# A change to a kernel

A Trainium2 kernel in raw Bass. Each change is traced through the code before it is run; then its result is given, and at the end why.

## The inputs

From the reference program:

~~~python
kernel_name = 'mk_seq_postln_d1_jaxref_r8_9aef4d'
~~~

The reference program's inputs, by name, type and shape:

~~~text
L0_attn_x: float32 [2, 2048, 128]
L0_attn_Wq: float32 [128, 512]
L0_attn_Wk: float32 [128, 512]
L0_attn_Wv: float32 [128, 128]
L0_attn_Wb: float32 [128, 4]
L0_attn_Wg: float32 [128, 128]
L0_attn_Wo: float32 [128, 128]
L0_attn_norm_w: float32 [32]
L0_ffn_gate_w: float32 [8, 128]
L0_ffn_w1: float32 [8, 128, 448]
L0_ffn_w2: float32 [8, 448, 128]
L0_ffn_w3: float32 [8, 128, 448]
~~~

## The kernel

This version passes the check below. Parts that the changes do not touch are left out, as marked.

~~~python
from contextlib import ExitStack
import numpy as np
import concourse.bass as bass
from concourse import mybir
F32 = mybir.dt.float32
F32R = mybir.dt.float32r
BF16 = mybir.dt.bfloat16
I32 = mybir.dt.int32
U32 = mybir.dt.uint32
ALU = mybir.AluOpType
ACT = mybir.ActivationFunctionType
AX = mybir.AxisListType
P = 128
B, S, D = 2, 2048, 128
H, DK, DV = 4, 128, 32
E, F, TOPK = 8, 448, 2
CAP = int(S * TOPK / E * 1.25)
FC, FT = F // P, F % P
HID = 2 * FC + 1
NT = B * S // P
NP = NT // B
U = B * H
# ... lines 23 to 25 left out
HALF = CAP // 2
# ... lines 27 to 31 left out
VW = H * DV + H
XW = D + E
# ... lines 34 to 48 stand in the diff
def wait(eng, sem, value):
    if isinstance(value, int) and value <= 0:
        return
    eng.wait_ge(sem, value)
# ... lines 53 to 56 left out
        self.eng, self.sem, self.n, self.off = eng, sem, 0, 0
# ... lines 58 to 70 left out
def bc(ap, axis, n):
    shape = list(ap.shape)
    shape.insert(axis, n)
    return ap.unsqueeze(axis).to_broadcast(shape)
# ... lines 75 to 77 left out
def chunks_of(s):
    i, g = s % 4 - 1, s // 4
    return (i, FC + 1 + i, g) if i >= 0 else (FC, None, g)
# ... lines 81 to 86 left out
def flipped(k):
    return (XB, slice(0, 512)) if k == 0 else (REST, slice(256, 256 + P))
def build(nc, x, xT, WkT, WqT, Wvb, Wg, Wo, norm_w, gateT, w13_in, w2, out):
# ... lines 90 to 96 stand in the diff
    ctx = ExitStack()
    with ctx:
        def sb(name, shape, dt=F32):
            return ctx.enter_context(nc.sbuf_tensor(name, shape, dt))
        def sem(name):
            return ctx.enter_context(nc.semaphore(name))
        ps = ctx.enter_context(nc.psum_tensor("ps", [P, 8, 512], F32))
# ... lines 104 to 111 left out
        pcol = sb("pcol", [P, 1])
        low = sb("low", [P, 1])
# ... lines 114 to 120 stand in the diff
        one = sb("one", [P, 1])
        zeros = sb("zeros", [P, 8 * W])
        ids = sb("ids", [P, NP, B, TOPK])
# ... lines 124 to 129 left out
        wg = sb("wg", [P, H * DV])
# ... lines 131 to 133 left out
        rx = sb("rx", [P, XW])
        nw = sb("nw", [P, 1])
# ... lines 136 to 164 stand in the diff
        x32T = sb("x32T", [P, 2, U, 32])
        x32 = sb("x32", [P, U, 32])
        z64 = sb("z64", [P, U, 32])
        x64 = sb("x64", [P, H, 64])
        z128 = sb("z128", [P, H, 64])
        TT = sb("TT", [P, U, P])
        Zs = sb("Zs", [P, B, H * DV])
        KSt = sb("KSt", [P, B, P])
        R = sb("R", [P, U, DV])
        dT = sb("dT", [P, B, P])
        dl = sb("dl", [P, U, DV])
# ... lines 176 to 207 left out
        w2s = sb("w2s", [P, 2, FC + 1, D])
        xe = sb("xe", [P, 2, CT, W])
        xeTh = sb("xeTh", [P, 2, CAP], F32R)
# ... lines 211 to 216 stand in the diff
        row_f = sb("row_f", [P, CT])
        row = sb("row", [P, 2, CT], U32)
        gs = sb("gs", [P, 2, CT])
        ye = xk[:, 1, 0:2 * CT].rearrange("p (a i) d -> p a i d", a=2)
        rows_l = xTs[:].rearrange("p b (t d) -> p (b t) d", d=D)
# ... lines 222 to 240 left out
        v_out = sem("v_out")
# ... lines 242 to 245 left out
        emptied = {"y": (y_free, 2), "v": (v_out, 1), "kk": (a_out, 2), "gq": (gq_out, 2), "g": (g_out, 1),
                   "kq": (pt_out, 2)}
        den_out = sem("den_out")
        den_st = sem("den_st")
        den_ld = sem("den_ld")
        a_st = sem("a_st")
        ss_ld = sem("ss_ld")
        ab_ld = sem("ab_ld")
# ... lines 254 to 260 stand in the diff
        silu_out = sem("silu_out")
        xh_out = sem("xh_out")
# ... lines 263 to 273 left out
        z128_mm = sem("z128_mm")
# ... lines 275 to 277 left out
        ks_mm = sem("ks_mm")
# ... lines 279 to 330 left out
        def tiles_of(g):
            return slice(LG * g, LG * g + LG)
# ... lines 333 to 335 left out
        def cols(n):
            return slice(n * P, n * P + P)
        @block.sync
        def _(sp):
            part = S // XT_CHUNKS
            def load_xT(k):
                sp.dma_start(xTs[:, :, k * part:(k + 1) * part],
# ... lines 343 to 347 left out
            for dst, src in ((wg, Wg), (wo0, Wo), (gt, gateT)):
                sp.dma_start(dst[:], src[:, :]).then_inc(w_ld, 16)
            for h in range(H):
                sp.dma_start(nw[h * DV:(h + 1) * DV, :], norm_w.rearrange("(d o) -> d o", o=1)).then_inc(w_ld, 16)
            x_rows = x.rearrange("(b t p) d -> p b t d", b=B, p=P)
            def load_xk(k):
                half = slice(k * NP // 2, (k + 1) * NP // 2)
                for b in range(B):
# ... lines 356 to 371 stand in the diff
                sp.dma_start(bd_d[n % 2].rearrange("(b h) t -> h b t", b=B),
                             eb[:, n % 2].rearrange("h (b t) -> h b t", b=B)).then_inc(den_st, 16)
                sp.wait_ge(a_out, 2 * n + 2)
                wait(sp, ab_ld, 16 * n)
# ... lines 376 to 398 stand in the diff
                    load_xk(p // 5)
                at(send_blocks, p)
            xs_n = xs_d[0:ROWS, :].rearrange("(n p i) d -> n p i d", p=P, i=CT)
            def load_weights(e, we):
# ... lines 403 to 406 left out
                sp.dma_start(w2s[:, we, 0:FC], w2[bass.ds(e, 1), 0:FC * P].rearrange("o (c p) d -> p (o c) d", p=P)
                             ).then_inc(w2_ld[we], 16)
                sp.dma_start(w2s[FT:P, we, FC], w2[bass.ds(e, 1), FC * P:F].rearrange("o p d -> p (o d)")
# ... lines 410 to 416 left out
            sp.wait_ge(scat[0], 64 * (NP // 2))
            sp.wait_ge(scat[1], 64 * (NP // 2))
            sp.wait_ge(x1_st[0], 16 * (NP // 2))
            sp.wait_ge(x1_st[1], 16 * (NP // 2))
# ... lines 421 to 429 left out
            for g in range(NT // LG):
                if g % (NP // LG) == 0:
                    sp.wait_ge(y_back[g // (NP // LG)], 16 * CT * E)
# ... lines 433 to 439 left out
        def _(pe):
            mm = nc.tensor.matmul
# ... lines 442 to 448 left out
            def have_x(n):
                pe.wait_ge(xT_ld[n * XT_CHUNKS // NP], 16)
# ... lines 451 to 455 left out
            def setup_rest():
                pe.wait_ge(w_ld, 16 * (4 + H))
                for h in range(H):
                    last = mm(ps[:, ZA, D * h:D * h + D], wqT[:, h, :], wkT[:, h, :], start=True, stop=True)
                last.then_inc(setup_mm, 1)
                pe.wait_ge(consts_dve, 1)
                mm(ps[:, MB, 0:E], avg[:], gt[:], start=True, stop=True).then_inc(setup_mm, 1)
# ... lines 463 to 466 left out
                mm(ps[:, OB, 256:256 + E], woT[:], rx[:, D:XW], start=True, stop=True).then_inc(setup_mm, 1)
            def keys(n, g):
                have_x(n)
                to = free_bank("y", n, g)
                for k in range(2):
                    last = mm(ps[:, to, 256 * k:256 * k + 256].rearrange("p (b t) -> p b t", b=B),
                              Mk[:, 2 * g + k, :], xTs[:, :, cols(n)], start=True, stop=True)
                last.then_inc(fill_mm, 1)
            def values(n):
                to = free_bank("v", n)
                for b in range(B):
                    mm(ps[:, to, P * b:P * b + P], xTs[:, b, cols(n)], wvb[:, 0:H * DV], start=True, stop=True)
                mm(ps[0:H, to, 256:512].rearrange("p (b t) -> p b t", b=B), wvb[:, H * DV:VW], xTs[:, :, cols(n)],
                   start=True, stop=True).then_inc(fill_mm, 1)
# ... lines 481 to 487 stand in the diff
                    pe.wait_ge(setup_act, 2)
                to = free_bank("gq", n, g)
                for k in range(2):
                    last = mm(ps[:, to, 256 * k:256 * k + 256].rearrange("p (b t) -> p b t", b=B),
                              Nq[:, 2 * g + k, :], xTs[:, :, cols(n)], start=True, stop=True)
                last.then_inc(fill_mm, 1)
            def key_query(n, b):
                pe.wait_ge(gq_out, 2 * n + 2)
                to = free_bank("kq", n, b)
                mm(ps[:, to, :], xTs[:, b, cols(n)], gq[:, n % 2, b].rearrange("p h t -> p (h t)"),
                   start=True, stop=True).then_inc(fill_mm, 1)
            def gate_in(n):
                to = free_bank("g", n)
                mm(ps[:, to, 0:2 * P].rearrange("p (b t) -> p b t", b=B), wg[:], xTs[:, :, cols(n)],
                   start=True, stop=True).then_inc(fill_mm, 1)
            def z_32(n):
                pe.wait_ge(xh_out, n + 1)
                wait(pe, t128_out, n)
                apart(pe)
# ... lines 507 to 513 stand in the diff
                pe.wait_ge(z32_out, n + 1)
                apart(pe)
                for u in range(U):
                    for k in range(4):
                        s = slice(32 * k, 32 * k + 32)
                        last = mm(ps[s, LV, 256 + 16 * u:256 + 16 * u + 16], xi[s, n % 2, u, :], z32[s, u, :],
                                  start=True, stop=True)
                last.then_inc(w32_mm, 1)
            def z_64(n):
                pe.wait_ge(x32_out, n + 1)
                apart(pe)
# ... lines 525 to 531 stand in the diff
                pe.wait_ge(z64_out, n + 1)
                apart(pe)
                for u in range(U):
                    for m in range(2):
                        s = slice(64 * m, 64 * m + 32)
                        last = mm(ps[s, LV, 256 + 32 * u:256 + 32 * u + 32], x32[s, u, :], z64[s, u, :],
                                  start=True, stop=True)
                last.then_inc(w64_mm, 1)
            def z_128(n):
                pe.wait_ge(tdiag_out, n + 1)
                pe.wait_ge(t64_out, n + 1)
                apart(pe)
# ... lines 544 to 550 stand in the diff
                pe.wait_ge(z128_out, n + 1)
# ... lines 552 to 554 left out
                for h in range(H):
                    for b in range(B):
                        s = slice(64 * b, 64 * b + 64)
                        last = mm(ps[s, LV, 256 + 64 * h:256 + 64 * h + 64], x64[s, h, :], z128[s, h, :],
                                  start=True, stop=True)
                last.then_inc(w128_mm, 1)
            def state_keys(p):
# ... lines 562 to 566 left out
                apart(pe)
# ... lines 568 to 574 stand in the diff
                for b in range(B):
                    last = nc.tensor.transpose(ps[:, CB, 256 + P * b:256 + P * b + P], KSt[:, b, :], ident[:])
                last.then_inc(tr1_mm, 1)
            def deltas(p):
# ... lines 579 to 581 left out
                for u in range(U):
                    b, h = u // H, u % H
                    last = mm(ps[DV * h:DV * h + DV, CB, P * b:P * b + P], R[:, u, :], TT[:, u, :],
                              start=True, stop=True)
                last.then_inc(dT_mm, 1)
            def turn_deltas(p):
# ... lines 588 to 591 left out
            def state_queries(p):
                wait(pe, orms_out, p)
                apart(pe)
                for b in range(B):
                    for h in range(H):
                        mm(ps[DV * h:DV * h + DV, OB, P * b:P * b + P], Zs[:, b, DV * h:DV * h + DV],
                           gq[:, p % 2, b, h, :], start=(b == 0), stop=False, skip_group_check=True)
            def new_state(p):
                pe.wait_ge(xk_ld[p * 2 // NP], 16 * B)
# ... lines 601 to 610 left out
            def outputs(p):
# ... lines 612 to 619 left out
            def head_sums(p):
                pe.wait_ge(o_out, p + 1)
                mm(ps[:, OB, 256:512], heads[:], osq[:], start=True, stop=True).then_inc(sum_mm, 1)
            def project_x(p):
# ... lines 624 to 627 left out
                for b in range(B):
                    mm(ps[:, MB, XW * b:XW * b + XW], xTs[:, b, cols(p)], rx[:], start=(b == 0), stop=False,
                       skip_group_check=True)
            def project(p):
                pe.wait_ge(og_out, p + 1)
                for b in range(B):
                    last = mm(ps[:, MB, XW * b:XW * b + XW], og[:, P * b:P * b + P], wox[:], start=False, stop=True,
                              skip_group_check=True)
                last.then_inc(proj_mm, 1)
            def count(p):
                if p:
                    mm(ps[:, ZA, 256:256 + B * E], rest[:], M[:, 1 - p % 2].rearrange("p b e -> p (b e)"),
# ... lines 640 to 642 left out
                mm(ps[:, ZA, 256:256 + B * E], tri[:], M[:, p % 2].rearrange("p b e -> p (b e)"),
                   start=False, stop=True, skip_group_check=True).then_inc(cum_mm, 1)
            setup_keys()
            pe.wait_ge(wv_ld, 16)
# ... lines 647 to 680 stand in the diff
                wait(pe, ye_ready, CT * (n - 1))
                for i in range(CT):
                    at, cols = flipped(i // 4)
                    last = nc.tensor.transpose(ps[:, at, cols.start + P * (i % 4):cols.start + P * (i % 4) + P],
                                               xe[:, par, i, 0:D], ident[:])
                last.then_inc(xeT_mm, 1)
            def hidden(n, e, we, par):
# ... lines 688 to 691 left out
                for s in range(8):
                    c1, c3, g = chunks_of(s)
                    cols = slice(HALF * g, HALF * g + HALF)
                    for k, c in enumerate((c1, c3)):
# ... lines 696 to 704 left out
                        for t, (w_, x_) in enumerate(((wh, xeTh), (wh, xeTl), (wl, xeTh))):
                            last = mm(ps[:, HB[fill % 5], 0:HALF], w_[:, P * c:P * c + P], x_[:, par, cols],
# ... lines 707 to 722 left out
            pe.wait_ge(slot_ready, NP)
# ... lines 724 to 741 left out
        def _(act):
            link = Link(act, link_act)
            af = nc.scalar.activation
            nc.scalar.preload_act_table_set("natural_log_exp_and_others")
            def filled(kind, n, part=0):
                act.wait_ge(fill_mm, PLACE[kind, n, part] + 1)
# ... lines 748 to 766 stand in the diff
                wait(act, o_mm, n - 1)
                af(gq[:, n % 2, :, 2 * g:2 * g + 2, :].rearrange("p b h t -> p h b t"),
                   ps[:, src, :].rearrange("p (h b t) -> p h b t", h=2, b=B), ACT.Copy).then_inc(gq_out, 1)
            def gate_out(n):
                src = filled("g", n)
                wait(act, silu_out, n)
                af(G[:], ps[:, src, 0:2 * P], ACT.Copy)
                af(eg[:], ps[:, src, 0:2 * P], ACT.Exp, scale=-1.0).then_inc(g_out, 1)
            def gate_sigmoid(n):
                act.wait_ge(g_out, n + 1)
                link(af(lsg[:], eg[:], ACT.Ln, bias=one[:]))
                af(sg[:], lsg[:], ACT.Exp, scale=-1.0).then_inc(sg_out, 1)
# ... lines 779 to 785 stand in the diff
                af(dT[:], ps[:, CB, 0:256].rearrange("p (b t) -> p b t", b=B), ACT.Copy).then_inc(dT_out, 1)
            def deltas_turned(p):
                act.wait_ge(tr2_mm, p + 1)
                wait(act, o_mm, p)
                af(dl[:].rearrange("p u d -> p (u d)"), ps[:, CB, 256:512], ACT.Copy).then_inc(d_out, 1)
            def t_diag(n):
                act.wait_ge(x32_out, n + 1)
                wait(act, dT_mm, n)
                for k in range(4):
                    s = slice(32 * k, 32 * k + 32)
                    last = af(TT[s, :, 32 * k:32 * k + 32], x32T[s, n % 2], ACT.Copy)
                last.then_inc(tdiag_out, 1)
            def x64_diag(n):
                wait(act, w128_mm, n)
                for b in range(B):
                    for k in range(2):
                        s = slice(32 * k, 32 * k + 32)
                        last = af(x64[64 * b + 32 * k:64 * b + 32 * k + 32, :, 32 * k:32 * k + 32],
                                  x32[s, H * b:H * b + H, :], ACT.Copy)
                last.then_inc(x64_act, 1)
            def z128_copy(n):
                act.wait_ge(z128_mm, n + 1)
                wait(act, w128_mm, n)
                af(z128[:], ps[:, LV, 0:256].rearrange("p (h c) -> p h c", h=H), ACT.Copy).then_inc(z128_out, 1)
            def t128_copy(n):
# ... lines 811 to 816 left out
            def outputs_out(p):
                act.wait_ge(o_mm, p + 1)
                wait(act, og_out, p)
                af(osq[:], ps[:, OB, 0:2 * P], ACT.Square)
                af(o[:], ps[:, OB, 0:2 * P], ACT.Copy).then_inc(o_out, 1)
            def head_norms(p):
                act.wait_ge(sum_mm, p + 1)
                link(af(oln[:], ps[:, OB, 256:512], ACT.Ln, scale=1.0 / DV, bias=eps[:]))
                af(orms[:], oln[:], ACT.Exp, scale=-0.5).then_inc(orms_out, 1)
            def x1_rstd(p):
                act.wait_ge(ve_out, p + 1)
                link(af(vl[:], ve[:], ACT.Ln))
                af(rstd[:], vl[:], ACT.Exp, scale=-0.5).then_inc(rstd_out, 1)
            def softmax(p):
                act.wait_ge(nm_out, p + 1)
                for j in range(2):
                    last = af(e8[:, j, :], v8[:, j, :], ACT.Exp, scale=rstd[:, j:j + 1], bias=nm[:, j:j + 1],
# ... lines 834 to 842 left out
                                  zeros[:, 0:SPARE // P * W]).then_inc(xs_zero, 16)
# ... lines 844 to 876 stand in the diff
                act.wait_ge(xeT_mm, n + 1)
                wait(act, h_mm, 8 * (n - 1))
                for k, to in ((1, slice(512, CAP)), (0, slice(0, 512))):
                    at, cols = flipped(k)
                    af(xeTh[:, par, to], ps[:, at, cols], ACT.Copy).then_inc(xeT_ready, 1)
            def gate(n, s):
                act.wait_ge(h_mm, 8 * n + s + 1)
                wait(act, h_ready, 8 * n + s - 3)
                src, to = (slice(0, P), slice(0, P)) if s % 4 else (slice(0, FT), slice(FT, P))
                af(hs[to, s % 4, :], ps[src, HB[fill_of(s) % 5], 0:HALF], ACT.Silu).then_inc(hs_ready, 1)
            def y_out(n, par):
                wait(act, y_back[par], CT * (8 * n - 8 * par))
                act.wait_ge(row_ready, n + 1)
                for i in range(CT):
                    if i in (0, YT):
                        act.wait_ge(y_mm, 2 * n + 1 + i // YT)
                    af(ye[:, par, i, :], result_at(i), ACT.Identity,
                       scale=gs[:, par, i:i + 1]).then_inc(ye_ready, 1)
            def w_high(e, we, k):
                act.wait_ge(ew_ld[we], 8 * e + 16 - 8 * we)
                wait(act, h_mm, 16 * (e - 1))
                af(w13h[:, we, k, :], w13[:, we, k, :], ACT.Copy).then_inc(wh_ready, 1)
# ... lines 899 to 920 left out
            def normal(g):
                act.wait_ge(scale_ready, g + 1)
                for t in range(LG):
                    rows = rows_l[:, LG * g + t, :]
                    last = af(rows, rows, ACT.Identity, scale=rstd_l[:, g % 2, t:t + 1], bias=off_l[:, g % 2, t:t + 1])
                last.then_inc(last_ready, 1)
            nc.scalar.preload_act_table_set("natural_log_exp_and_others")
            for g in range(NT // LG):
                act.wait_ge(var_ready, g + 1)
                wait(act, scale_ready, g - 1)
                link(af(ln_l[:, g % 2], ve_l[:, g % 2], ACT.Ln))
                af(rstd_l[:, g % 2], ln_l[:, g % 2], ACT.Exp, scale=-0.5).then_inc(rstd_ready, 1)
# ... lines 933 to 936 left out
        def _(dve):
            link = Link(dve, link_dve)
            v = nc.vector
            for t in (TT, xi, Zs, x64):
                v.memset(t[:], 0.0)
# ... lines 942 to 948 stand in the diff
            link(v.tensor_scalar(pbit[:], pidx[:], 16, None, ALU.bitwise_and))
# ... lines 950 to 962 left out
            def prepare():
# ... lines 964 to 968 left out
                v.tensor_copy(woT[:], ps[:, OB, 0:P]).then_inc(setup_dve, 1)
# ... lines 970 to 976 stand in the diff
                v.tensor_scalar(x32T[:, n % 2, :, 0:16], xi[:, n % 2, U:2 * U, 0:16], low[:], None, ALU.mult)
                v.tensor_scalar(xh[:, n % 2], xi[:, n % 2, U:2 * U, 0:16], high[:], None, ALU.mult).then_inc(xh_out, 1)
            def z32_copy(n):
                dve.wait_ge(z32_mm, n + 1)
                wait(dve, w32_mm, n)
                v.tensor_scalar(z32[:], ps[:, LV, 0:128].rearrange("p (u c) -> p u c", u=U), low[:], None,
                                ALU.mult).then_inc(z32_out, 1)
            def x32_copy(n):
                dve.wait_ge(w32_mm, n + 1)
                dve.wait_ge(xh_out, n + 1)
                link(v.tensor_tensor(x32T[:, n % 2, :, 16:32], xh[:, n % 2],
                                     ps[:, LV, 256:384].rearrange("p (u c) -> p u c", u=U), ALU.subtract))
                wait(dve, w64_mm, n)
                wait(dve, x64_act, n)
                v.transpose(x32[:].rearrange("p u c -> p (u c)"),
                            x32T[:, n % 2].rearrange("p u c -> p (u c)")).then_inc(x32_out, 1)
            def z64_copy(n):
                dve.wait_ge(z64_mm, n + 1)
                for m in range(2):
                    s = slice(64 * m, 64 * m + 32)
                    last = v.tensor_copy(z64[s], ps[s, LV, 0:256].rearrange("p (u c) -> p u c", u=U))
                last.then_inc(z64_out, 1)
            def t64_copy(n):
                dve.wait_ge(w64_mm, n + 1)
                wait(dve, dT_mm, n)
                for m in (1, 0):
                    s = slice(64 * m, 64 * m + 32)
                    last = v.tensor_scalar(TT[s, :, 64 * m + 32:64 * m + 64],
                                           ps[s, LV, 256:512].rearrange("p (u c) -> p u c", u=U), -1.0, None, ALU.mult)
                last.then_inc(t64_out, 1)
            def x64_turned(n):
                dve.wait_ge(t64_out, n + 1)
                wait(dve, w128_mm, n)
                for u in range(U):
                    b, h = u // H, u % H
                    last = v.transpose(x64[64 * b + 32:64 * b + 64, h, 0:32], TT[0:32, u, 32:64])
                last.then_inc(x64_dve, 1)
            def keys_read(p):
                dve.wait_ge(ks_mm, p + 1)
                v.tensor_copy(KSt[:], ps[:, CB, 0:256].rearrange("p (b t) -> p b t", b=B)).then_inc(ks_out, 1)
            def residues(p):
                dve.wait_ge(tr1_mm, p + 1)
                dve.wait_ge(vk_out, p + 1)
                wait(dve, dT_mm, p)
                v.tensor_tensor(R[:], Vk[:, p % 2], ps[:, CB, 256:512].rearrange("p (u d) -> p u d", u=U),
                                ALU.subtract).then_inc(r_out, 1)
# ... lines 1023 to 1036 stand in the diff
            def masked(n, b):
                dve.wait_ge(fill_mm, PLACE["kq", n, b] + 1)
                wait(dve, o_mm, n - 1)
                v.tensor_tensor(PT[:, n % 2, H * b:H * b + H, :],
                                ps[:, bank("kq", n, b), :].rearrange("p (h t) -> p h t", h=H),
                                bc(upper[:], 1, H), ALU.mult).then_inc(pt_out, 1)
            def gated_values(p):
# ... lines 1044 to 1046 left out
            def gated_out(p):
# ... lines 1048 to 1052 left out
            def normalise(p):
# ... lines 1054 to 1067 left out
            def experts(p):
# ... lines 1069 to 1077 left out
            def offsets(p):
# ... lines 1079 to 1081 left out
            def x1_out(p):
# ... lines 1083 to 1090 left out
            def place(p):
# ... lines 1092 to 1105 left out
                v.scalar_tensor_tensor(out=x1[:, p % 2, :, :, D + 1], in0=cnt[:].rearrange("p (j k) -> p j k", j=B),
                                       scalar=float(CAP), in1=wv[:], op0=ALU.is_le,
# ... lines 1108 to 1132 stand in the diff
                    wait(dve, y_mm, 2 * (n - 1))
                c, c3, g = chunks_of(s)
                rows_ = slice(0, P) if c3 else slice(FT, P)
                at = HB[(fill_of(s) + (1 if c3 else 0)) % 5]
                v.tensor_tensor(hb[rows_, par, c, HALF * g:HALF * g + HALF], ps[rows_, at, 0:HALF], hs[rows_, s % 4, :],
# ... lines 1138 to 1153 left out
            def x_low(n, par):
                for k, cols in ((1, slice(512, CAP)), (0, slice(0, 512))):
                    dve.wait_ge(xeT_ready, 2 * n + 2 - k)
                    at, turned = flipped(k)
                    v.tensor_tensor(xeTl[:, par, cols], ps[:, at, turned], xeTh[:, par, cols].bitcast(F32),
# ... lines 1159 to 1202 left out
        def _(pool):
# ... lines 1204 to 1206 left out
            for t, fill in ((ident, 0.0), (upper, 1.0), (id16, 0.0), (heads, 1.0)):
# ... lines 1208 to 1213 left out
            by_head = heads[:].rearrange("p (b c) -> p b c", c=DV)
            link(g.affine_select(out=by_head, in_=by_head, compare_op=ALU.is_ge, fill=0.0, base=0,
                                 pattern=[[-DV, H], [0, DV]], channel_multiplier=1))
            link(g.affine_select(out=by_head, in_=by_head, compare_op=ALU.is_ge, fill=0.0, base=DV - 1,
                                 pattern=[[DV, H], [0, DV]], channel_multiplier=-1))
            g.iota(pidx[:], pattern=[[0, 1]], base=0, channel_multiplier=1).then_inc(consts_pool, 1)
            g.iota(ids[:], pattern=[[P, NP], [S, B], [0, TOPK]], base=1, channel_multiplier=1,
                   allow_small_or_imprecise_dtypes=True)
            g.affine_select(out=id16[:], in_=id16[:], compare_op=ALU.not_equal, fill=1.0, base=0,
# ... lines 1223 to 1230 stand in the diff
                    link(g.tensor_tensor(pr_, bc(a16[:, j + 1:, j], 2, j + 1), bc(xs[:, 0, j, 0:j + 1], 1, m), ALU.mult))
                    link(g.tensor_tensor(xs[:, 0, j + 1:, 0:j + 1], xs[:, 0, j + 1:, 0:j + 1], pr_, ALU.subtract))
                apart(pool)
                g.tensor_copy(xs[:, 1], xs[:, 0].rearrange("p r c -> p c r")).then_inc(solved, 1)
            def scatter(p):
# ... lines 1236 to 1239 left out
                for j in range(2):
                    for k in range(TOPK):
                        to = slot[:, p % 2, 2 * j + k:2 * j + k + 1]
                        g.indirect_dma_start(out=xs_d[:, :], out_offset=bass.IndirectOffsetOnAxis(ap=to, axis=0),
                                             in_=x1[:, p % 2, j, k, :], in_offset=None, compute_op=ALU.add
                                             ).then_inc(scat[p % 2], 16)
            def silu_of(n):
                pool.wait_ge(sg_out, n + 1)
                wait(pool, og_out, n - 1)
                g.tensor_tensor(silu[:, n % 2], G[:], sg[:], ALU.mult).then_inc(silu_out, 1)
            def scaled_values(n):
# ... lines 1251 to 1263 stand in the diff
                for i in range(CT):
                    pool.wait_ge(ye_ready, CT * n + i + 1)
# ... lines 1266 to 1274 left out
def kernel(L0_attn_x, L0_attn_Wq, L0_attn_Wk, L0_attn_Wv, L0_attn_Wb, L0_attn_Wg, L0_attn_Wo, L0_attn_norm_w,
# ... lines 1276 to 1279 left out
    arrays = {
# ... lines 1281 to 1287 left out
        "w13_in": np.ascontiguousarray(np.concatenate([np.asarray(L0_ffn_w1), np.asarray(L0_ffn_w3)[..., FC * P:],
# ... lines 1289 to 1297 left out
~~~

## The check

Each version is built for the chip and then run in the instruction-level simulator with its race detector on. The run must end, and the outputs must be finite and agree with the reference within bounds. A version can fail by a data race, a semaphore race, a deadlock, NaN or inf, wrong values, a read of memory that it has not written, or a refusal by the build. The simulator fills memory that was never written with NaN and refuses most reads of bytes that still belong to an earlier tile. The race detector takes semaphore waits and drains, with what follows from them, as order. Queue order serves between TensorE's matmuls and transposes, except in the row-tile case below; on another engine it does not order a compute instruction's write after an earlier compute instruction's read, whatever the distance. It also counts as data races, when nothing orders them, two engines on one PSUM bank and 32-partition quadrant, reads included; two matmuls from different row tiles of one tiling mode into one bank and quadrant; and two Pool instructions in which different Q7 cores both read or both write the same 16 partitions, the cores being counted from each operand's start partition. A wait on an engine's compute instruction covers its earlier compute instructions. Most reads of SBUF or PSUM bytes last written under another tensor's name are refused, padding included.

## Change 1, to the kernel above

~~~diff
--- before.py
+++ after.py
@@ -34,15 +34,19 @@
 XS_ZEROS = ROWS // P // 8
 XT_CHUNKS = 4
 LV, ZA, CB, OB, MB = 3, 4, 5, 6, 7
-STEP_FILLS = (("v", 1, 0), ("kk", 1, 0), ("kq", 4, 1), ("g", 3, 0), ("gq", 3, 0), ("gq", 3, 1), ("kk", 1, 1),
-              ("y", 0, 0), ("kq", 3, 0), ("y", 0, 1))
-LAST = 8
+STEP_FILLS = (("v", 1, 0), ("kk", 1, 0), ("kq", 5, 1), ("g", 4, 0), ("gq", 4, 0), ("gq", 4, 1), ("kk", 1, 1),
+              ("y", 0, 0), ("kq", 4, 0), ("y", 0, 1))
+LAST = 9
+YR, AR, VR = 4, 4, 3
 def order_of_fills():
     return [(kind, p - back, part) for p in range(NP + LAST) for kind, back, part in STEP_FILLS if 0 <= p - back < NP]
 FILLS = order_of_fills()
 PLACE = {f: i for i, f in enumerate(FILLS)}
 def bank(kind, n, part=0):
     return PLACE[kind, n, part] % 3
+def at_pair(what, n):
+    if 0 <= n < NP and n % 2:
+        what(n // 2)
 def at(what, n, *rest):
     if 0 <= n < NP:
         what(n, *rest)
@@ -90,7 +94,7 @@
     xs_d = nc.dram_tensor("slots_in", (ROWS + SPARE, W), F32, kind="Internal").ap()
     x1_d = nc.dram_tensor("x1_store", (NT * P + 2 * CAP, D), F32, kind="Internal").ap()
     ad_d = nc.dram_tensor("a_diag", (U * 4, 2 * BLK), F32, kind="Internal").ap()
-    xi_d = nc.dram_tensor("inv16", (2, U * P, 16), F32, kind="Internal").ap()
+    xi_d = nc.dram_tensor("inv16", (2, 2, U * P, 16), F32, kind="Internal").ap()
     bd_d = nc.dram_tensor("den_store", (2, U, P), F32, kind="Internal").ap()
     def tile_of(rows, t):
         return rows.rearrange("(b t p) d -> p b t d", b=B, p=P)[:, :, t, :]
@@ -114,7 +118,7 @@
         high = sb("high", [P, 1])
         spare = sb("spare", [P, 4])
         shift = sb("shift", [P, 4])
-        id16 = sb("id16", [64, 16, 16])
+        id16 = sb("id16", [P, 16, 16])
         heads = sb("heads", [P, P])
         eps = sb("eps", [P, 1])
         tiny = sb("tiny", [P, 1])
@@ -136,29 +140,28 @@
         gt = sb("gt", [P, E])
         xTs = sb("xTs", [P, B, S])
         xk = sb("xk", [P, B, NP, D])
-        y = sb("y", [P, 3, B, H, P])
+        y = sb("y", [P, YR, B, H, P])
         gq = sb("gq", [P, 2, B, H, P])
-        A = sb("A", [P, 3, U, P])
         PT = sb("PT", [P, 2, U, P])
-        V = sb("V", [P, 2, B, H * DV])
+        V = sb("V", [P, VR, B, H * DV])
         G = sb("G", [P, 2 * P])
         Vk = sb("Vk", [P, 2, U, DV])
         silu = sb("silu", [P, 2, 2 * P])
-        ssd = sb("ssd", [P, 2, U])
+        ssd = sb("ssd", [P, 3, U])
         lns = sb("lns", [P, U])
         sq = sb("sq", [P, 2, U])
         eb = sb("eb", [H, 2, 2 * P])
         eg = sb("eg", [P, 2 * P])
         lsg = sb("lsg", [P, 2 * P])
         sg = sb("sg", [P, 2 * P])
-        ab = sb("ab", [64, 256])
-        denb = sb("denb", [64, 16])
-        denp = sb("denp", [64, 16])
-        cden = sb("cden", [64, 16])
-        c2b = sb("c2b", [64, 16])
-        a16 = sb("a16", [64, 16, 16])
-        xs = sb("xs", [64, 2, 16, 16])
-        prod = sb("prod", [64, 240])
+        ab = sb("ab", [P, 256])
+        denb = sb("denb", [P, 16])
+        denp = sb("denp", [P, 16])
+        cden = sb("cden", [P, 16])
+        c2b = sb("c2b", [P, 16])
+        a16 = sb("a16", [P, 16, 16])
+        xs = sb("xs", [P, 2, 16, 16])
+        prod = sb("prod", [P, 240])
         xi = sb("xi", [P, 2, 2 * U, 32])
         xh = sb("xh", [P, 2, U, 16])
         z32 = sb("z32", [P, U, 16])
@@ -211,6 +214,7 @@
         xeTl = sb("xeTl", [P, 2, CAP], F32R)
         hs = sb("hs", [P, 4, HALF])
         hb = sb("hb", [P, 2, FC + 1, CAP])
+        A = hb[:].rearrange("p a c t -> p (a c t)")[:, 0:AR * U * P].rearrange("p (r u t) -> p r u t", r=AR, u=U)
         filled_s = sb("filled_s", [P, CT])
         row_m = sb("row_m", [P, CT])
         row_k = sb("row_k", [P, CT])
@@ -254,7 +258,7 @@
         c2_out = sem("c2_out")
         solved = sem("solved")
         xi_st = sem("xi_st")
-        xi_ld = sem("xi_ld")
+        xi_ld = [sem("xi_ld0"), sem("xi_ld1")]
         sq_out = sem("sq_out")
         vk_out = sem("vk_out")
         sg_out = sem("sg_out")
@@ -356,16 +360,19 @@
                     sp.dma_start(xk[:, b, half, :], x_rows[:, b, half, :]).then_inc(xk_ld[k], 16)
             blocks = ad_d.rearrange("b (k x) -> (b k) x", x=BLK)[:, 0:512].rearrange("b (r c) -> b r c", c=32)[:, :, 0:16]
             diagonal = ad_d.rearrange("b (r x) -> (b r) x", x=33)[:, 0:1].rearrange("(u p) o -> p u o", u=U)
-            def send_inverse(n):
-                sp.wait_ge(solved, n + 1)
-                wait(sp, xi_ld, 16 * n)
-                sp.dma_start(xi_d.rearrange("t (b r) c -> b t (r c)", r=16),
-                             xs[:].rearrange("p t r c -> p t (r c)")).then_inc(xi_st, 16)
+            def send_inverse(q):
+                sp.wait_ge(solved, q + 1)
+                for k in range(2):
+                    wait(sp, xi_ld[k], 16 * q)
+                for k in range(2):
+                    sp.dma_start(xi_d[k].rearrange("t (b r) c -> b t (r c)", r=16),
+                                 xs[64 * k:64 * k + 64].rearrange("p t r c -> p t (r c)")).then_inc(xi_st, 16)
             def load_inverse(n):
-                sp.wait_ge(xi_st, 16 * n + 16)
+                sp.wait_ge(xi_st, 32 * (n // 2) + 32)
                 wait(sp, w32_mm, n - 1)
                 wait(sp, xh_out, n - 1)
-                sp.dma_start(xi[:, n % 2, :, 0:16], xi_d.rearrange("t (u r) c -> r (t u) c", r=P)).then_inc(xi_ld, 16)
+                sp.dma_start(xi[:, n % 2, :, 0:16], xi_d[n % 2].rearrange("t (u r) c -> r (t u) c", r=P)
+                             ).then_inc(xi_ld[n % 2], 16)
             def send_blocks(n):
                 sp.wait_ge(den_out, n + 1)
                 wait(sp, den_ld, 16 * (n - 1))
@@ -376,23 +383,24 @@
                 wait(sp, ss_ld, 16 * n)
                 for k in range(4):
                     sp.dma_start(ad_d[k::4, 0:1024].rearrange("u (r c) -> r u c", c=32),
-                                 A[32 * k:32 * k + 32, n % 3, :, 32 * k:32 * k + 32]).then_inc(a_st, 16)
+                                 A[32 * k:32 * k + 32, n % AR, :, 32 * k:32 * k + 32]).then_inc(a_st, 16)
             def load_blocks(n):
-                wait(sp, c2_out, n)
+                half = slice(64 * (n % 2), 64 * (n % 2) + 64)
+                wait(sp, c2_out, n // 2)
                 sp.wait_ge(den_st, 16 * n + 16)
-                sp.dma_start(denb[:], bd_d[n % 2].rearrange("u (k r) -> (u k) r", r=16)).then_inc(den_ld, 16)
+                sp.dma_start(denb[half], bd_d[n % 2].rearrange("u (k r) -> (u k) r", r=16)).then_inc(den_ld, 16)
                 sp.wait_ge(a_st, 64 * n + 64)
-                sp.dma_start(ab[:].rearrange("p (r c) -> p r c", c=16), blocks).then_inc(ab_ld, 16)
-                wait(sp, sq_out, n - 1)
-                sp.dma_start(ssd[:, n % 2, :].unsqueeze(2), diagonal, allow_slow_non_contiguous=True).then_inc(ss_ld, 16)
+                sp.dma_start(ab[half].rearrange("p (r c) -> p r c", c=16), blocks).then_inc(ab_ld, 16)
+                wait(sp, sq_out, n - 2)
+                sp.dma_start(ssd[:, n % 3, :].unsqueeze(2), diagonal, allow_slow_non_contiguous=True).then_inc(ss_ld, 16)
             def store_x1(p):
                 sp.wait_ge(x1_ready, p + 1)
                 sp.dma_start(tile_of(x1_d[0:NT * P], p), x1[:, p % 2, :, 0, 0:D]).then_inc(x1_st[p % 2], 16)
             for p in range(NP + LAST):
                 at(load_blocks, p - 1)
-                at(send_inverse, p - 2)
-                at(load_inverse, p - 2)
-                at(store_x1, p - 5)
+                at_pair(send_inverse, p - 2)
+                at(load_inverse, p - 3)
+                at(store_x1, p - 6)
                 if p in (1, 3, 6):
                     load_xT(1 + (1, 3, 6).index(p))
                 if p in (2, 5):
@@ -481,7 +489,7 @@
             def key_key(n, b):
                 pe.wait_ge(y_free, 2 * n + 2)
                 to = free_bank("kk", n, b)
-                mm(ps[:, to, :], xTs[:, b, cols(n)], y[:, n % 3, b].rearrange("p h t -> p (h t)"),
+                mm(ps[:, to, :], xTs[:, b, cols(n)], y[:, n % YR, b].rearrange("p h t -> p (h t)"),
                    start=True, stop=True).then_inc(fill_mm, 1)
             def queries(n, g):
                 if n == 0:
@@ -507,7 +515,7 @@
                 for u in range(U):
                     for k in range(4):
                         s = slice(32 * k, 32 * k + 32)
-                        last = mm(ps[s, LV, 16 * u:16 * u + 16], A[s, n % 3, u, s], xh[s, n % 2, u, :],
+                        last = mm(ps[s, LV, 16 * u:16 * u + 16], A[s, n % AR, u, s], xh[s, n % 2, u, :],
                                   start=True, stop=True)
                 last.then_inc(z32_mm, 1)
             def w_32(n):
@@ -525,7 +533,7 @@
                 for u in range(U):
                     for m in range(2):
                         s, t = slice(64 * m, 64 * m + 32), slice(64 * m + 32, 64 * m + 64)
-                        last = mm(ps[s, LV, 32 * u:32 * u + 32], A[t, n % 3, u, s], x32T[t, n % 2, u, :],
+                        last = mm(ps[s, LV, 32 * u:32 * u + 32], A[t, n % AR, u, s], x32T[t, n % 2, u, :],
                                   start=True, stop=True)
                 last.then_inc(z64_mm, 1)
             def w_64(n):
@@ -544,7 +552,7 @@
                 for h in range(H):
                     for b in range(B):
                         u, s = H * b + h, slice(64 * b, 64 * b + 64)
-                        last = mm(ps[s, LV, 64 * h:64 * h + 64], A[64:128, n % 3, u, 0:64], TT[64:128, u, 64:128],
+                        last = mm(ps[s, LV, 64 * h:64 * h + 64], A[64:128, n % AR, u, 0:64], TT[64:128, u, 64:128],
                                   start=True, stop=True)
                 last.then_inc(z128_mm, 1)
             def w_128(n):
@@ -568,7 +576,7 @@
                 for b in range(B):
                     for h in range(H):
                         last = mm(ps[DV * h:DV * h + DV, CB, P * b:P * b + P], Zs[:, b, DV * h:DV * h + DV],
-                                  y[:, p % 3, b, h, :], start=True, stop=True)
+                                  y[:, p % YR, b, h, :], start=True, stop=True)
                 last.then_inc(ks_mm, 1)
             def turn_keys(p):
                 pe.wait_ge(ks_out, p + 1)
@@ -647,34 +655,34 @@
             pe.wait_ge(setup_act, 1)
             for p in range(NP + LAST):
                 at(values, p - 1)
-                at(turn_keys, p - 4)
-                at(z_128, p - 4)
+                at(turn_keys, p - 5)
+                at(z_128, p - 5)
                 at(key_key, p - 1, 0)
-                at(project, p - 5)
-                at(key_query, p - 4, 1)
-                at(w_128, p - 4)
-                at(gate_in, p - 3)
-                at(queries, p - 3, 0)
-                at(deltas, p - 4)
-                at(state_queries, p - 4)
-                at(queries, p - 3, 1)
-                at(turn_deltas, p - 4)
+                at(project, p - 6)
+                at(key_query, p - 5, 1)
+                at(w_128, p - 5)
+                at(gate_in, p - 4)
+                at(queries, p - 4, 0)
+                at(deltas, p - 5)
+                at(state_queries, p - 5)
+                at(queries, p - 4, 1)
+                at(turn_deltas, p - 5)
                 at(key_key, p - 1, 1)
                 if p == 1:
                     setup_rest()
-                at(count, p - 5)
-                at(z_32, p - 3)
-                at(outputs, p - 4)
-                at(project_x, p - 4)
+                at(count, p - 6)
+                at(z_32, p - 4)
+                at(outputs, p - 5)
+                at(project_x, p - 5)
                 at(keys, p, 0)
-                at(w_32, p - 3)
-                at(new_state, p - 4)
-                at(key_query, p - 3, 0)
-                at(z_64, p - 3)
-                at(head_sums, p - 4)
-                at(state_keys, p - 3)
+                at(w_32, p - 4)
+                at(new_state, p - 5)
+                at(key_query, p - 4, 0)
+                at(z_64, p - 4)
+                at(head_sums, p - 5)
+                at(state_keys, p - 4)
                 at(keys, p, 1)
-                at(w_64, p - 3)
+                at(w_64, p - 4)
             def flip(n, par):
                 pe.wait_ge(xe_ld[par], 8 * n + 16 - 8 * par)
                 wait(pe, xl_ready, 2 * n)
@@ -748,19 +756,19 @@
                 return PLACE[kind, n, part] % 3
             def keys_out(n, g):
                 src = filled("y", n, g)
-                wait(act, ks_mm, n - 2)
-                af(y[:, n % 3, :, 2 * g:2 * g + 2, :].rearrange("p b h t -> p h b t"),
+                wait(act, ks_mm, n - YR + 1)
+                af(y[:, n % YR, :, 2 * g:2 * g + 2, :].rearrange("p b h t -> p h b t"),
                    ps[:, src, :].rearrange("p (h b t) -> p h b t", h=2, b=B), ACT.Copy).then_inc(y_free, 1)
             def values_out(n):
                 src = filled("v", n)
                 wait(act, den_st, 16 * (n - 1))
                 af(eb[:, n % 2], ps[0:H, src, 256:512], ACT.Exp, scale=-1.0).then_inc(den_out, 1)
-                wait(act, vk_out, n - 1)
-                af(V[:, n % 2], ps[:, src, 0:256].rearrange("p (b c) -> p b c", b=B), ACT.Copy).then_inc(v_out, 1)
+                wait(act, vk_out, n - VR + 1)
+                af(V[:, n % VR], ps[:, src, 0:256].rearrange("p (b c) -> p b c", b=B), ACT.Copy).then_inc(v_out, 1)
             def key_key_out(n, b):
                 src = filled("kk", n, b)
-                wait(act, z128_mm, n - 2)
-                af(A[:, n % 3, H * b:H * b + H, :], ps[:, src, :].rearrange("p (h t) -> p h t", h=H),
+                wait(act, z128_mm, n - AR + 1)
+                af(A[:, n % AR, H * b:H * b + H, :], ps[:, src, :].rearrange("p (h t) -> p h t", h=H),
                    ACT.Copy).then_inc(a_out, 1)
             def queries_out(n, g):
                 src = filled("gq", n, g)
@@ -779,7 +787,7 @@
             def key_norms(n):
                 act.wait_ge(ss_ld, 16 * n + 16)
                 wait(act, vk_out, n - 1)
-                link(af(lns[:], ssd[:, n % 2], ACT.Ln, bias=tiny[:]))
+                link(af(lns[:], ssd[:, n % 3], ACT.Ln, bias=tiny[:]))
                 af(sq[:, n % 2], lns[:], ACT.Exp, scale=0.5).then_inc(sq_out, 1)
             def deltas_out(p):
                 act.wait_ge(dT_mm, p + 1)
@@ -844,33 +852,33 @@
             act.wait_ge(setup_mm, 1)
             af(Mk[:].rearrange("p h d -> p (h d)"), ps[:, LV, :], ACT.Copy).then_inc(setup_act, 1)
             for p in range(NP + LAST):
-                at(z128_copy, p - 6)
+                at(z128_copy, p - 7)
                 at(key_key_out, p - 3, 0)
-                at(t128_copy, p - 6)
-                at(x1_rstd, p - 7)
-                at(queries_out, p - 5, 0)
-                at(deltas_out, p - 6)
-                at(gate_out, p - 5)
-                at(deltas_turned, p - 6)
+                at(t128_copy, p - 7)
+                at(x1_rstd, p - 8)
+                at(queries_out, p - 6, 0)
+                at(deltas_out, p - 7)
+                at(gate_out, p - 6)
+                at(deltas_turned, p - 7)
                 at(key_key_out, p - 3, 1)
                 if p == 3:
                     act.wait_ge(consts_dve, 1)
                     act.wait_ge(setup_mm, 2)
                     af(Nq[:].rearrange("p h d -> p (h d)"), ps[:, ZA, :], ACT.Copy, scale=SCALE).then_inc(setup_act, 1)
                     act.wait_ge(consts_pool, 1)
-                at(softmax, p - 7)
-                at(gate_sigmoid, p - 5)
-                at(key_norms, p - 4)
+                at(softmax, p - 8)
+                at(gate_sigmoid, p - 6)
+                at(key_norms, p - 5)
                 clear(p, 0)
-                at(queries_out, p - 5, 1)
-                at(outputs_out, p - 6)
+                at(queries_out, p - 6, 1)
+                at(outputs_out, p - 7)
                 clear(p, 1)
-                at(t_diag, p - 5)
-                at(head_norms, p - 6)
+                at(t_diag, p - 6)
+                at(head_norms, p - 7)
                 at(keys_out, p - 2, 0)
                 clear(p, 2)
                 at(keys_out, p - 2, 1)
-                at(x64_diag, p - 5)
+                at(x64_diag, p - 6)
                 at(values_out, p - 2)
                 clear(p, 3)
             def turn(n, par):
@@ -942,7 +950,6 @@
             v.memset(eps[:], EPS)
             v.memset(tiny[:], 1e-12)
             v.memset(one[:], 1.0)
-            v.memset(hb[0:FT, :, FC, :], 0.0)
             v.memset(w2s[0:FT, :, FC, :], 0.0)
             v.memset(avg[:], 1.0 / P)
             dve.wait_ge(consts_pool, 5)
@@ -970,7 +977,7 @@
                 dve.wait_ge(setup_mm, 5)
                 v.tensor_copy(wox[:, D:XW], ps[:, OB, 256:256 + E]).then_inc(setup_dve, 1)
             def inverse_in(n):
-                dve.wait_ge(xi_ld, 16 * n + 16)
+                dve.wait_ge(xi_ld[n % 2], 16 * (n // 2) + 16)
                 wait(dve, z32_mm, n - 1)
                 wait(dve, z64_mm, n - 1)
                 wait(dve, tdiag_out, n - 1)
@@ -1023,14 +1030,14 @@
             def state_copy(p):
                 dve.wait_ge(z_mm, p + 1)
                 v.tensor_copy(Zs[:], ps[:, ZA, 0:256].rearrange("p (b c) -> p b c", b=B)).then_inc(zs_out, 1)
-            def scale_blocks(n):
-                dve.wait_ge(den_ld, 16 * n + 16)
+            def scale_blocks(q):
+                dve.wait_ge(den_ld, 32 * q + 32)
                 link(v.tensor_scalar(denp[:], denb[:], 1.0, None, ALU.add))
-                dve.wait_ge(ab_ld, 16 * n + 16)
+                dve.wait_ge(ab_ld, 32 * q + 32)
                 link(v.scalar_tensor_tensor(out=cden[:], in0=ab[:, 0:256:17], scalar=1e-12, in1=denp[:], op0=ALU.add,
                                             op1=ALU.mult))
-                wait(dve, solved, n)
-                wait(dve, xi_st, 16 * n)
+                wait(dve, solved, q)
+                wait(dve, xi_st, 32 * q)
                 link(v.reciprocal(c2b[:], cden[:]))
                 v.tensor_tensor(a16[:], ab[:].rearrange("p (r c) -> p r c", c=16), bc(c2b[:], 2, 16), ALU.mult)
                 v.tensor_tensor(xs[:, 0], id16[:], bc(c2b[:], 2, 16), ALU.mult).then_inc(c2_out, 1)
@@ -1108,25 +1115,27 @@
                                        op1=ALU.mult).then_inc(slot_ready, 1)
             prepare()
             for p in range(NP + LAST):
-                at(x32_copy, p - 4)
-                at(state_copy, p - 5)
-                at(masked, p - 4, 0)
-                at(z64_copy, p - 4)
-                at(keys_read, p - 4)
-                at(gated_values, p - 5)
-                at(t64_copy, p - 4)
-                at(gated_out, p - 5)
-                at(x64_turned, p - 4)
-                at(residues, p - 4)
-                at(scale_blocks, p - 2)
-                at(normalise, p - 5)
-                at(masked, p - 4, 1)
-                at(experts, p - 5)
-                at(inverse_in, p - 3)
-                at(offsets, p - 5)
-                at(x1_out, p - 5)
-                at(z32_copy, p - 3)
-                at(place, p - 5)
+                at(x32_copy, p - 5)
+                at(state_copy, p - 6)
+                at(masked, p - 5, 0)
+                at(z64_copy, p - 5)
+                at(keys_read, p - 5)
+                at(gated_values, p - 6)
+                at(t64_copy, p - 5)
+                at(gated_out, p - 6)
+                at(x64_turned, p - 5)
+                at(residues, p - 5)
+                at_pair(scale_blocks, p - 2)
+                at(normalise, p - 6)
+                at(masked, p - 5, 1)
+                at(experts, p - 6)
+                at(inverse_in, p - 4)
+                at(offsets, p - 6)
+                at(x1_out, p - 6)
+                at(z32_copy, p - 4)
+                at(place, p - 6)
+            dve.wait_ge(z128_mm, NP)
+            v.memset(hb[0:FT, :, FC, :], 0.0)
             def gated(n, par, s):
                 dve.wait_ge(hs_ready, 8 * n + s + 1)
                 if s == 0:
@@ -1223,8 +1232,8 @@
                             pattern=[[-1, 16], [1, 16]], channel_multiplier=0)
             g.iota(iota8[:], pattern=[[1, E]], base=0, channel_multiplier=0,
                    allow_small_or_imprecise_dtypes=True).then_inc(consts_pool, 1)
-            def solve(n):
-                pool.wait_ge(c2_out, n + 1)
+            def solve(q):
+                pool.wait_ge(c2_out, q + 1)
                 for j in range(15):
                     m = 15 - j
                     pr_ = prod[:, 0:m * (j + 1)].rearrange("p (i c) -> p i c", c=j + 1)
@@ -1251,13 +1260,13 @@
                 pool.wait_ge(sq_out, n + 1)
                 pool.wait_ge(v_out, n + 1)
                 wait(pool, r_out, n - 1)
-                g.tensor_tensor(Vk[:, n % 2], V[:, n % 2].rearrange("p j (h d) -> p (j h) d", h=H),
+                g.tensor_tensor(Vk[:, n % 2], V[:, n % VR].rearrange("p j (h d) -> p (j h) d", h=H),
                                 bc(sq[:, n % 2], 2, DV), ALU.mult).then_inc(vk_out, 1)
             for p in range(NP + LAST):
-                at(solve, p)
-                at(scaled_values, p)
-                at(scatter, p - 3)
-                at(silu_of, p - 1)
+                at_pair(solve, p)
+                at(scaled_values, p - 1)
+                at(scatter, p - 4)
+                at(silu_of, p - 2)
             def send_back(n, par):
                 pool.wait_ge(row_ready, n + 1)
                 wait(pool, y_back[par], CT * (8 * n - 8 * par))
~~~

### Trace

1. The hunks in order.
 - Constants: `STEP_FILLS` moves `kq`, `g` and `gq` one step later, `LAST` becomes 9, the ring depths `YR, AR, VR = 4, 4, 3` appear, and `at_pair` runs a function once per odd n with n // 2.
 - `xi_d` gains a leading 2. `id16`, `ab`, `denb`, `denp`, `cden`, `c2b`, `a16`, `xs` and `prod` grow from 64 to 128 partitions.
 - `y` has 4 slots, `V` 3 and `ssd` 3. `A` becomes a view of `hb` with 4 slots.
 - `xi_ld` splits in two.
 - SP: `send_inverse` is paired, `load_inverse` indexes a half, and `load_blocks` fills half the partitions and waits `c2_out` at n // 2.
 - PE, ACT, DVE and Pool: slot indices and step offsets change, and `scale_blocks` and `solve` are paired.
 - The `hb` memset moves behind `dve.wait_ge(z128_mm, NP)`.

2. Is the alias in range? `hb` is [128, 2, 4, 640], so 5120 floats per partition. `A` takes 4·8·128 = 4096. Both are the same tensor, so the name rule is not met. The memset covers rows 0 to 63 at flat 1920–2559 and 4480–5119; the first range lies inside `A`. Its last readers are the PE matmuls, ending with `z128_mm`, and `wait_ge(z128_mm, NP)` asks for all 16. The DMA reads of `A` precede, through a_st, ab_ld, c2_out, solved and the xi load, the same `z_128`. `gated` follows on DVE, and its completion covers the memset. The alias closes.

3. Do the rings hold? `keys_out(n)` waits `ks_mm` n−3, so `state_keys(n-4)`, the last user of slot n % 4, is done; for n=4 that is value 1. `A`: `z128_mm` n−3 covers `z_128(n-4)`. `V`: `vk_out` n−2 covers `scaled_values(n-3)`. `ssd`: `sq_out` n−2 covers `key_norms(n-3)`. Each count equals the reuse distance, so no slot is overwritten early.

4. Does the pairing deadlock? For q=0: SP loads blocks 0 at p=1 and 1 at p=2. DVE runs `scale_blocks(0)` at p=3 on `den_ld` and `ab_ld` 32. Pool solves at its p=1. SP sends at p=3, then `load_inverse(0)` at p=3 and `load_inverse(1)` at p=4. DVE uses them in `inverse_in` at p=4 and 5. For q=7: load 15 at p=16, `scale_blocks(7)` at p=17, send at p=17, load 15 at p=18, `inverse_in(15)` at p=19; NP+LAST=25 leaves room. `load_blocks(2q)` waits `c2_out` q, set in DVE step 2q+1, whose inputs SP issued at p=2q. The printed chain has no cycle.

5. Are the new operands initialised? `denb` and `ab` halves 0–63 and 64–127 are both loaded before the 32q+32 waits. `id16` is built as a whole tile. `xs` is sent as two 64-partition slices into `xi_d[0]` and `xi_d[1]`. DVE and Pool use SBUF operands starting at partition 0. Legal.

6. Is each reused DMA semaphore still waited on only when a single set of increments can meet it? `xi_ld[k]`: the next load on one parity needs the next `send_inverse`, which waits both parities at 16q. Closed. `xi_st`: SP waits 32(q+1) before sending q+1. Closed. `ab_ld`: `send_blocks(n)` waits 16n, which is every load issued so far. `ss_ld` likewise. Closed.

7. `den_ld` remains: `send_blocks(n)` has `wait(sp, den_ld, 16 * (n - 1))`, while `load_blocks(n-1)` was issued earlier in the same step. That leaves n loads issued and n−1 waited for. What made n−1 unambiguous before? `wait(sp, c2_out, n)` in `load_blocks(n)`: `scale_blocks(n-1)` had waited `den_ld` 16n, so load n was issued only after loads 0..n−1 had landed.

8. By hand after the change. p=1: `load_blocks(0)` issues den load 0; `send_blocks(1)` waits `den_ld` at 0, which is skipped, then `ab_ld` 16. p=2: `load_blocks(1)` has n // 2 = 0, so the `c2_out` wait is skipped; after `den_st` 32 den load 1 is issued. Then `send_blocks(2)` waits `den_ld` 16. The only printed wait that would cover load 0, `den_ld` 32 in `scale_blocks(0)`, belongs to DVE and is not yet reflected to SP. Loads 0 and 1 both feed the semaphore, and either one, or a mixture, can bring it to 16.

9. Does another wait imply load 0? SP did wait `ab_ld` 16 for a load issued after den load 0, but that is another DMA's semaphore. The Trainium skill's page on DMA says completion is not FIFO per issuing engine, and that two in-flight DMAs sharing a semaphore let the later one's increments fill the earlier one's count. It also says an increment lands after earlier writes of the same SDMA engine, which could order these on the chip if the engine sets match; the check, however, takes semaphore waits as order, and no wait links the two loads.

10. A middle trip, n=8: `load_blocks(7)` waits `c2_out` 3, covering loads 0 to 5. Loads 6 and 7 are open at `den_ld` 112. Last, n=14: `load_blocks(13)` waits `c2_out` 6, so 12 and 13 are open at 208. Odd n is clean: at n=3 load 2 waited `c2_out` 1, covering 0 and 1, and the wait asks for 32. So every even n from 2 is affected. What it guards is `bd_d[n % 2]`: `send_blocks(2)` rewrites `bd_d[0]`, which load 0 reads, so the DRAM hazard rests on this ambiguous wait.

11. Weighing: rings, alias, pairing order and initialisation close. The `den_ld` wait at n=2 occurs on every run and comes early. The forecast is a semaphore race on `den_ld`, with the DRAM overwrite of `bd_d` as the data race behind it; a pass remains possible if same-queue loads are counted as ordered.

Verdict before the run: it fails with a semaphore race (chance of passing: 24 in 100).

### Result

The version passed the check. It also gave the right result on a Trainium2 chip.

## Why change 1 passed

A near version failed with a semaphore race:

~~~text
SemaphoreRace: DVE (I-8835) waits for semaphore $131 xi_ld >= 240, which can be met by SP (I-441) (incremented it to 240) and also by SP (I-447) (incremented it to 256): on hardware the wait may pass after either.
~~~

From that version to this one:

~~~diff
--- before.py
+++ after.py
@@ -259,5 +259,5 @@
         solved = sem("solved")
         xi_st = sem("xi_st")
-        xi_ld = sem("xi_ld")
+        xi_ld = [sem("xi_ld0"), sem("xi_ld1")]
         sq_out = sem("sq_out")
         vk_out = sem("vk_out")
@@ -363,5 +363,6 @@
             def send_inverse(q):
                 sp.wait_ge(solved, q + 1)
-                wait(sp, xi_ld, 32 * q)
+                for k in range(2):
+                    wait(sp, xi_ld[k], 16 * q)
                 for k in range(2):
                     sp.dma_start(xi_d[k].rearrange("t (b r) c -> b t (r c)", r=16),
@@ -372,5 +373,5 @@
                 wait(sp, xh_out, n - 1)
                 sp.dma_start(xi[:, n % 2, :, 0:16], xi_d[n % 2].rearrange("t (u r) c -> r (t u) c", r=P)
-                             ).then_inc(xi_ld, 16)
+                             ).then_inc(xi_ld[n % 2], 16)
             def send_blocks(n):
                 sp.wait_ge(den_out, n + 1)
@@ -977,5 +978,5 @@
                 v.tensor_copy(wox[:, D:XW], ps[:, OB, 256:256 + E]).then_inc(setup_dve, 1)
             def inverse_in(n):
-                dve.wait_ge(xi_ld, 16 * n + 16)
+                dve.wait_ge(xi_ld[n % 2], 16 * (n // 2) + 16)
                 wait(dve, z32_mm, n - 1)
                 wait(dve, z64_mm, n - 1)
~~~

The easiest break was a wait that two DMA loads in flight could meet. In the near version `inverse_in(14)` waited `xi_ld >= 240`. SP issues `load_inverse(14)` at p=17 and `load_inverse(15)` at p=18, and `send_inverse` pairs them, so no `xi_ld` wait lies between. The message names those increments, 240 and 256. The split gives load 14 `xi_ld[0]` at 128 and load 15 `xi_ld[1]`. The next load on either parity follows `wait(sp, xi_ld[k], 16 * q)`.

Earlier even loads were likely spared because SP, before the next load, waited for later stores of its own: `sp.wait_ge(a_st, 64 * n + 64)` in `load_blocks`. That stops after p=16, which fits 240 being the value reported.

`den_ld` holds in the same way. Before den load n-1, `send_blocks(n-1)` waited `ab_ld` at 16(n-1), and each `ab` load follows its den load on SP. The Trainium skill's DMA page makes the increment a strongly ordered write, landing after every earlier write of that SDMA engine; both loads have an outer dimension of 64, hence k=16. That the checker credits this is inferred from the pass and the 240, not stated in a message.

The trace in hindsight. Step 9 went wrong. It held the decisive fact, `ab_ld` 16 for a load issued after den load 0, then dropped it because "no wait links the two loads". It left "if the engine sets match" untested. The printed shapes settle that: `denb[half]` and `ab[half]` have 64 partitions, and their DRAM sides 64 rows, so both use 16 engines. Step 8 had even placed the `ab_ld` 16 wait before den load 1. At n=2 the count 16 was therefore already reached by load 0 alone. So step 8's "The only printed wait that would cover load 0" is false, and so is its "either one, or a mixture, can bring it to 16". Step 7 named only the `c2_out` wait as what made the count unambiguous; the `ab_ld` wait in `send_blocks`, which the change leaves alone, gives the same order.

Step 10's "every even n from 2 is affected", and its claim that the `bd_d` hazard rests on an ambiguous wait, fall with it; so do both faults forecast in step 11. The passing version has neither. Non-FIFO completion, cited in step 9, is the page's warning about a later DMA on fewer engines, which is not this case. Step 6 closed `xi_ld[k]` correctly, but did not name loads 14 and 15 as the pair the split separates.

To carry over. When pairing work removes a wait between two DMA loads on one semaphore, check whether the issuing queue still waits, between them, for a later DMA of its own spread over the same 16 engines. Check the last trips too, where the loop's other DMAs that the queue waits for may have already ended.
